# Graph attention layer with residual, normalization and a small per-node network

A Trainium2 kernel in Tile, and a series of changes to it. Each change is traced through the code, then its result is given.

The first part walks over node tiles: ScalarE gathers row statistics through `stats`, TensorE forms `pt[t]` from split operands, and VectorE, ScalarE and GpSimd turn it into `u`, `tr[k]` and the head sums that go to `T`. Statistics are finished per set of tiles by the generator `deviations`, which writes `rstd` and, for sets from `late` on, a small tile `s3` that is transposed into `ps`, copied into `sT` and used as the left operand of a bias matmul with `bT`. Two generators, `chain` and `work`, are advanced by `next` calls between the other instructions, so the trip number decides where their steps stand in each engine's stream. The small PSUM pool `nq` has one buffer per tag, and Tile's dependencies and slot releases order the engines. Later parts gather rows per edge, sum messages per node, add the residual and run the per-node network, with a slower path under `tc.If(flag > 0)`.

## The inputs

The reference program's inputs, by name, type and shape:

~~~text
x: float32 [6250, 512]
src: int32 [100000]
dst: int32 [100000]
edge_attr_8: float32 [100000, 8]
L0_gnn_W: float32 [512, 512]
L0_gnn_b: float32 [512]
L0_gnn_w_att_src: float32 [8, 64]
L0_gnn_w_att_dst: float32 [8, 64]
L0_ffn_Wa: float32 [3, 160, 160]
L0_ffn_ba: float32 [3, 160]
L0_ffn_Ws: float32 [3, 160, 160]
L0_ffn_bs: float32 [3, 160]
~~~

## The kernel

This version passes the check below. Parts that the changes do not touch are left out, as marked.

~~~python
import math
from types import SimpleNamespace
import numpy as np
import concourse.bass as bass
import concourse.tile as tile
from concourse import mybir
from concourse.bass import ds
F32 = mybir.dt.float32
F32R = mybir.dt.float32r
BF16 = mybir.dt.bfloat16
I32 = mybir.dt.int32
AF = mybir.ActivationFunctionType
ALU = mybir.AluOpType
AX = mybir.AxisListType
SP_ONLY = [mybir.EngineType.SP]
IN_RANGE = "edge endpoints are node numbers"
P = 128
D = 512
HEADS = 8
HD = 64
HW_ = HD + 1
ROW = HEADS * HW_
CPW = 3
WE = CPW * P
SPAN = 64
RING = 48
EPS = 1e-5
FAR = 99999
NEG = -1.0e30
MAGIC = 12582912.0
RANGE = 80.0
RB = 7
EARLY = (4,7)
PB = 4
MARGIN = 1.6
ACT_HEADS = 2
GBUFS = 7
AB = 8
LATE = 5
TAIL = (2, 2)
NEAR = 0.1
YIELD = 0.5
SEM = 0.15
DMA = (0.7, 1.2)
LAG = (0, 0, 10, 12, 18)
RW = 2
SPLIT = ((0, 0), (0, 1), (0, 2), (1, 0), (1, 1), (2, 0))
NF = 6 * len(SPLIT)
FREE = ()
class Plan:
    def __init__(self, n, e):
# ... lines 52 to 58 left out
        self.count = [self.W0, self.NW - self.W0]
        self.TB = TB = min(int(min(n, n * (self.W0 * WE / e) ** 2)) // P, NT - 1)
        self.span = [[], []]
        for g in range(self.NG):
            for k in range(2):
                i = self.window(g, k)
                if i is None:
                    self.span[k].append(SPAN)
                else:
                    rows = n * (min((i + 1) * WE, e) ** 2 - (i * WE) ** 2) / e**2
                    self.span[k].append(min(math.ceil(rows + 2 * math.sqrt(rows + 1)) + 2, SPAN))
        self.first = [np.cumsum([0] + [r - 1 for r in rows]) for rows in self.span]
        self.covers = self.first[0][-1] >= (TB + 1) * P and self.first[1][-1] >= (NT - TB) * P
        def group_of(t, s):
            w = math.sqrt(min((t + 1 - s) * P, n) / n) * e / WE
            g = math.ceil(w + MARGIN) if s == 0 else self.NW - 1 - math.floor(w - MARGIN)
            return min(max(int(g), 0), self.NG - 1)
        self.ready = {}
        for t in range(NT):
# ... lines 78 to 80 left out
        for c in TAIL if NT > 2 * PB else []:
            sizes.insert(0, c)
            k -= c
        while k > 0:
            sizes.insert(0, min(PB, k))
            k -= PB
        self.batches, i = [], 0
        for c in sizes:
            self.batches.append(order[i : i + c])
            i += c
    def window(self, g, s):
        return (g if s == 0 else self.NW - 1 - g) if 0 <= g < self.count[s] else None
    def late(self, b):
        return min(self.ready[t] for t in self.batches[b]) >= self.NG - LATE and len(self.batches[b]) <= CPW
    def ring_windows(self, g):
        age = [(g - k // 2) % (P // 2) for k in range(P)]
        return [self.window(g - a, k % 2) if a < RING else None for k, a in enumerate(age)]
def host_arrays(plan, x, src, dst, attr, W, b, wsrc, wdst, Wa, ba, Ws, bs):
    c = np.ascontiguousarray
    f = np.float32
    N, E, NT, NP, NCH, NW = plan.N, plan.E, plan.NT, plan.NP, plan.NCH, plan.NW
    A = {}
# ... lines 103 to 117 left out
    for g in range(plan.NG):
        for k in range(2):
            w = plan.window(g, k)
            for q in range(CPW):
                cho.append(w * CPW + q if w is not None and w * CPW + q < NCH else -1)
    cho = np.array(cho)
    good = cho >= 0
    NC = len(cho)
    def chunks(a, fill):
        o = np.full((NC,) + a.shape[1:], fill, a.dtype)
        o[good] = a[cho[good]]
        return o
# ... lines 130 to 141 left out
    LW = plan.LW = 4 * -(-(2 * plan.NG) // 4)
# ... lines 143 to 219 left out
    K = np.zeros((P, 478), f)
# ... lines 221 to 225 left out
    K[:, 257:321] = np.tile(16 - np.arange(16), 4)
# ... lines 227 to 235 left out
    return A
def bc(ap, shape):
    return ap.to_broadcast(shape)
def rsqrt_steps(nc, pool, v, n, out):
    i = pool.tile([P, n], I32, name="rs_i")
    t = pool.tile([P, n], F32, name="rs_t")
# ... lines 242 to 246 left out
    for k in range(3):
# ... lines 248 to 253 left out
        y = out
def run_all(steps):
    for _ in steps:
        pass
class Thread:
    def __init__(self, rank, begin, make, end, order):
        self.rank, self.begin, self.make, self.end, self.order = rank, begin, make, end, order
        self.steps = None
class Scheduler:
    def __init__(self):
        self.free = dict.fromkeys("VPASG", 0.0)
        self.done = {}
        self.threads = []
        self.queue = 0.0
    def add(self, rank, begin, make, end=None, order=()):
        self.threads.append(Thread(rank, begin, make, end, order))
# ... lines 270 to 281 left out
    def ready(self, th):
        t = th.t0
        for a in th.after:
            d = th.own if a is None or isinstance(a, str) else self.done
            if a not in d:
                return None
            t = max(t, d[a])
        return t
    def run(self):
        while self.threads:
            for th in list(self.threads):
                if th.steps is None and all(b in self.done for b in th.begin + th.order):
                    th.t0 = th.last = max((self.done[b] for b in th.begin), default=0.0)
                    th.own = {None: th.t0}
                    th.steps = th.make()
                    self.advance(th)
            best = None
            for e in "GVPAS":
                c = [(max(self.free[e], r), th) for th in self.threads if th.steps is not None and th.engine == e
                     for r in (self.ready(th),) if r is not None]
                if not c:
                    continue
                first = min(t for t, _ in c)
                t, th = min((x for x in c if x[0] <= first + NEAR), key=lambda x: (x[1].rank, x[0]))
                t, th = min((x for x in c if x[0] <= t + YIELD * th.cost), key=lambda x: (x[1].rank, x[0]))
                if best is None or t < best[0]:
                    best = (t, th)
# ... lines 309 to 311 left out
            if isinstance(th.delay, tuple):
                self.queue = max(self.queue, end + DMA[0]) + th.delay[0] / 360e3
                end = self.queue + DMA[1]
            else:
                end += th.delay
            th.last = max(th.last, end)
            th.own[None] = end if None in th.after else max(th.own[None], end)
            if isinstance(th.name, str):
                th.own[th.name] = end
# ... lines 321 to 323 left out
class Banks:
    def __init__(self, pool, n, sched=None):
        self.pool, self.n, self.sched = pool, n, sched
        self.taken, self.number, self.read = 0, {}, {}
        self.update()
    def update(self):
        if self.sched is not None:
            t = 0.0
            for m in (1, 2):
                k = self.taken - self.n + m - 1
                t = None if t is None else max(t, self.read[k]) if k in self.read else t if k < 0 else None
                if t is None:
                    self.sched.done.pop(("bank", m), None)
                else:
                    self.sched.done[("bank", m)] = t
    def take(self):
        t = self.pool.tile([P, D], F32, name="bank")
        self.number[id(t)] = (self.taken, t)
        self.taken += 1
        self.update()
        return t
    def free(self, t):
        k, _ = self.number.pop(id(t))
        if self.sched is not None:
            self.read[k] = self.sched.now + SEM
            self.update()
def program(tc, plan, x, xT, src_l, dst_l, dnx_l, attr_l, src_e, dst_e, attr_e, anchor, low, high,
            cov, lo_q, ready, need, W, vec, l0, l1, l2, fb0, fb1, fb2, const, out):
    nc = tc.nc
    N, NT, NP, NCH, NG = plan.N, plan.NT, plan.NP, plan.NCH, plan.NG
    NC, LW, TB = 2 * CPW * NG, plan.LW, plan.TB
    PSUM = bass.MemoryType.PSUM
    dram = tc.alloc_tile_pool(name="dram", bufs=1, space=bass.MemoryType.DRAM)
    cp = tc.alloc_tile_pool(name="cp", bufs=1)
    T = dram.tile([NP, ROW], F32, name="T")
    EDM = dram.tile([2 * NP + 2 * SPAN, 48], BF16, name="EDM")
    AGG = [dram.tile([NP + P, ROW], F32, name="AGG0"), dram.tile([NP + P, ROW], F32, name="AGG1")]
    ks = cp.tile([P, 478], F32, name="ks")
# ... lines 362 to 370 left out
    src_sb = cp.tile([P, NC], I32, name="src_sb")
    lreg = cp.tile([1, LW], I32, name="lreg")
    dloc = cp.tile([P, NC], F32, name="dloc")
    dlb = cp.tile([P, NC], BF16, name="dlb")
    loq = cp.tile([P, NT], F32, name="loq")
    narrow = cp.tile([P, 1], F32, name="narrow")
    idb = cp.tile([P, P], BF16, name="idb")
    bad = cp.tile([1, 8], F32, name="bad")
    ones = cp.tile([P, P], F32, name="ones")
    mxb = cp.tile([P, 16], F32, name="mxb")
    ES = cp.tile([P, NT, HEADS], F32, name="ES")
    EV = cp.tile([P, NT, 16], F32, name="EV")
    E3 = cp.tile([P, NT, 3, 16], BF16, name="E3")
    w0 = cp.tile([NF, 5 * P], BF16, name="w0")
    w1 = cp.tile([P, 2 * P + 64 + 5 * P], F32, name="w1")
    w2 = cp.tile([P, 2 * P], F32, name="w2")
    q0 = cp.tile([P, 5], F32, name="q0")
    q1 = cp.tile([P, 5], F32, name="q1")
    q2 = cp.tile([P, 1], F32, name="q2")
    with tc.tile_pool(name="n1", bufs=1) as n1, tc.tile_pool(name="n2", bufs=2) as n2, \
            tc.tile_pool(name="n3", bufs=3) as n3, tc.tile_pool(name="n4", bufs=4) as n4, \
            tc.tile_pool(name="np", bufs=5, space=PSUM) as npp, \
            tc.tile_pool(name="nq", bufs=1, space=PSUM) as nq, tc.manual_schedule():
        xv = x.rearrange("(p t) d -> p t d", t=NT)
        Tv = T.rearrange("(p t) d -> p t d", t=NT)
        LEAD = RB + 3
        xr, xt, xs, pt, tr, s3s = {}, {}, {}, {}, {}, {}
        nm = n1.tile([P, NT], F32, name="nm")
        ssq = n1.tile([P, NT], F32, name="ssq")
        var = n1.tile([P, NT], F32, name="var")
        rstd = n1.tile([P, NT], F32, name="rstd")
        waste = n1.tile([P, D], F32, name="waste")
        starts = [0, EARLY[0]]
        while starts[-1] < NT:
            starts.append(starts[-1] + (RB if len(starts) > 2 else EARLY[1]))
        late = sum(EARLY)
        def load_x(t):
            if t < NT:
                xr[t] = n4.tile([P, D], F32, name="xr")
                nc.sync.dma_start(xr[t], xv[:, t, :])
        def load_xT(t):
            if t < NT:
                xt[t] = n4.tile([P, D], F32, name="xt")
                nc.sync.dma_start(xt[t], xT[t])
        def stats(t):
            if t < NT:
                nc.scalar.activation(waste, xr[t], AF.Copy, scale=-1.0 / D, accum_out=nm[:, t : t + 1])
                nc.scalar.activation(waste, xr[t], AF.Square, bias=nm[:, t : t + 1], accum_out=ssq[:, t : t + 1])
        def upper(t, e):
            if t < NT:
                xs[t] = [n3.tile([P, D], F32R, name=f"x{k}") for k in range(2)]
                if e is nc.scalar:
                    e.activation(xs[t][0], xt[t], AF.Copy)
                else:
                    e.tensor_copy(xs[t][0], xt[t])
        def lower(t):
            if t < NT:
                e = nc.gpsimd if t >= late and t % 4 == 1 else nc.vector
                e.tensor_tensor(out=xs[t][1], in0=xt[t], in1=xs[t][0], op=ALU.subtract)
        def deviations(t0):
            n = min(NT, starts[starts.index(t0) + 1]) - t0
            c = slice(t0, t0 + n)
            yield
            nc.vector.tensor_scalar(var[:, c], ssq[:, c], 1.0 / D, EPS, op0=ALU.mult, op1=ALU.add)
            yield from rsqrt_steps(nc, n2, var[:, c], n, rstd[:, c])
            if t0 < late:
                return
            sg = n2.tile([P, RB], F32, name="sg")
            s1 = n2.tile([P, RB], F32R, name="s1")
            s3 = n2.tile([P, RB, 3], F32, name="s3")
            yield
            nc.vector.tensor_tensor(out=sg[:, :n], in0=var[:, c], in1=rstd[:, c], op=ALU.mult)
            yield
            nc.vector.tensor_copy(s1[:, :n], sg[:, :n])
            yield
            nc.vector.tensor_copy(s3[:, :n, 0:2], bc(s1[:, :n, None], [P, n, 2]))
            yield
            nc.vector.tensor_tensor(out=s3[:, :n, 2:3], in0=sg[:, :n, None], in1=s1[:, :n, None], op=ALU.subtract)
            s3s[t0] = s3[:, :n, :].rearrange("p t k -> p (t k)")
        nc.vector.memset(ones, 1.0)
        nc.scalar.activation(waste[:, 0:1], ones[:, 0:1], AF.Copy)
        wts = []
        for oc in range(4):
            wts.append(n1.tile([P, D], F32, name=f"wt{oc}"))
# ... lines 455 to 457 left out
        vb = n1.tile([P, 3 * D], F32, name="vb")
# ... lines 459 to 464 left out
        sT = [n1.tile([P // 2, P], F32, name=f"sT{k}") for k in range(2)]
        for a in sT:
            nc.vector.memset(a, 0.0)
        sT = [a.bitcast(F32R) for a in sT]
        zr = n1.tile([P, ROW], F32, name="zr")
        nc.gpsimd.memset(zr, 0.0)
        z = n1.tile([P, 48], BF16, name="z")
        nc.gpsimd.memset(z, 0.0)
        bT = n1.tile([P // 2, RB, D], F32, name="bT")
        nc.gpsimd.memset(bT, 0.0)
        WT = [n1.tile([P, 4, D], F32R, name=f"WT{k}") for k in range(2)]
        ms = n1.tile([P, 4], F32, name="ms")
        def center(oc):
            nc.scalar.activation(waste, wts[oc], AF.Copy, scale=-1.0 / D, accum_out=ms[:, oc : oc + 1])
            nc.vector.tensor_scalar(wts[oc], wts[oc], ms[:, oc : oc + 1], None, op0=ALU.add)
        def turn(oc):
            p_ = npp.tile([P, D], F32, name="pt")
# ... lines 482 to 484 left out
            o = [w[:, :, oc * P : (oc + 1) * P] for w in WT]
            nc.scalar.activation(o[0], pv_, AF.Copy)
            nc.vector.tensor_tensor(out=o[1], in0=pv_, in1=o[0], op=ALU.subtract)
        center(0)
# ... lines 489 to 497 left out
        b0 = n1.tile([h, D], F32R, name="b0")
        b1 = n1.tile([h, D], F32, name="b1")
        def bias_steps():
            yield
            nc.vector.tensor_copy(b0, vb[:h, 0:D])
            yield
            nc.vector.tensor_tensor(out=b1, in0=vb[:h, 0:D], in1=b0, op=ALU.subtract)
            yield
            nc.vector.tensor_scalar(b1, b1, halves[:h, 1:2], None, op0=ALU.mult)
            yield
            nc.vector.scalar_tensor_tensor(b1, b0, halves[:h, 0:1], b1, op0=ALU.mult, op1=ALU.add)
        for t in range(EARLY[0]):
            stats(t)
            load_x(t + 4)
        for _ in deviations(0):
            pass
        loi = n1.tile([1, LW], I32, name="loi")
        lon = n1.tile([1, LW], I32, name="lon")
        low_ = n1.tile([1, LW], I32, name="low")
        cvi = n1.tile([1, 2, LW], I32, name="cvi")
        ti = n1.tile([P, NC], I32, name="ti")
        tj = n1.tile([P, NC], I32, name="tj")
        lob = n1.tile([P, LW], I32, name="lob")
        lqi = n1.tile([P, NT], I32, name="lqi")
        nr = ready.shape[1] // 2
        rd = n1.tile([1, 2, nr], I32, name="rd")
        nd = n1.tile([1, 2, nr], F32, name="nd")
        v = n1.tile([P, NC], F32, name="v")
        vs = n1.tile([P, 1], F32, name="vs")
        sp = n1.tile([1, LW], F32, name="sp")
        df = n1.tile([1, 2, nr], F32, name="df")
        bx = n1.tile([1, 2], F32, name="bx")
        cf = n1.tile([1, LW], F32, name="cf")
        w0f = n1.tile([NF, 5 * P], F32, name="w0f")
        w0p = n1.tile([NF, 5 * P], BF16, name="w0p")
        w0s = n1.tile([NF, 5 * P], F32, name="w0s")
        aux = [(bT[3 * r : 3 * r + 3, r, :], b1[3 * r : 3 * r + 3, :]) for r in range(RB)]
        bT = bT.bitcast(F32R)
        aux += [
# ... lines 537 to 541 left out
        for k, rows in ((0, range(0, TB * P + 1, P)), (1, range(SPAN, SPAN + (NT - TB) * P, P))):
            for r in rows if not plan.covers else sorted({rows[0], rows[-1]}):
                aux.append((AGG[k][r : r + P, :], zr))
        def index_steps():
            yield
            nc.vector.tensor_tensor(out=sp, in0=lon, in1=low_, op=ALU.subtract)
            nc.vector.tensor_tensor(out=sp, in0=sp, in1=cvi[:, 1, :], op=ALU.is_gt)
            yield
            nc.vector.tensor_reduce(out=bad[:, 1:2], in_=sp, axis=AX.X, op=ALU.add)
            nc.vector.tensor_tensor(out=df[:, 0, :], in0=rd[:, 0, :], in1=nd[:, 0, :], op=ALU.is_lt)
            nc.vector.tensor_tensor(out=df[:, 1, :], in0=rd[:, 1, :], in1=nd[:, 1, :], op=ALU.is_ge)
            yield
            nc.vector.tensor_reduce(out=bad[:, 2:3], in_=df.rearrange("p k n -> p (k n)"), axis=AX.X, op=ALU.add)
            yield
            nc.vector.tensor_tensor(out=v, in0=tj, in1=ti, op=ALU.is_lt)
            yield
            nc.vector.tensor_reduce(out=vs, in_=v, axis=AX.X, op=ALU.add)
            yield
            yield
            pv = nq.tile([P, D], F32, name="pv")
            nc.tensor.matmul(pv[0:1, 0:1], vs, ones[:, 0:1], start=True, stop=True)
            yield
            nc.vector.tensor_copy(bad[:, 0:1], pv[0:1, 0:1])
            nc.vector.tensor_tensor(
                out=dloc.rearrange("p (w c) -> p w c", c=CPW), in0=ti.rearrange("p (w c) -> p w c", c=CPW),
                in1=bc(lob[:, : 2 * NG, None], [P, 2 * NG, CPW]), op=ALU.subtract)
            yield
            nc.vector.tensor_reduce(out=bx[:, 0:1], in_=bad[:, 0:3], axis=AX.X, op=ALU.add)
            nc.vector.tensor_scalar(bx[:, 1:2], bx[:, 0:1], 1.0, None, op0=ALU.min)
            yield
            yield
            nc.tensor.matmul(pv[:, 1:2], ones[0:1, :], bx[:, 1:2], start=True, stop=True)
            yield
            nc.vector.tensor_scalar(narrow, pv[:, 1:2], -1.0, 1.0, op0=ALU.mult, op1=ALU.add)
            nc.vector.tensor_copy(dlb, dloc)
            nc.vector.tensor_copy(loq, lqi)
            yield
            lv, lrv = (a.rearrange("p (g k) -> p g k", k=2) for a in (loi, sp))
            nc.vector.tensor_scalar(lrv[:, :, 0:1], lv[:, :, 0:1], (TB + 1) * P - 1, None, op0=ALU.min)
            nc.vector.tensor_scalar(lrv[:, :, 1:2], lv[:, :, 1:2], TB * P, 0, op0=ALU.subtract, op1=ALU.max)
            yield
            nc.vector.tensor_tensor(out=cf, in0=cvi[:, 0, :], in1=sp, op=ALU.subtract)
            yield
            nc.vector.scalar_tensor_tensor(lreg, cf, bx[:, 1:2], sp, op0=ALU.mult, op1=ALU.add)
            for k in range(3):
                yield
                nc.vector.tensor_copy(w0p, w0f)
                if k < 2:
                    nc.vector.tensor_tensor(out=w0f, in0=w0f, in1=w0p, op=ALU.subtract)
                yield
                if k == 0:
                    nc.vector.tensor_scalar(w0s, w0p, part[:NF, 0:1], None, op0=ALU.mult)
                else:
                    nc.vector.scalar_tensor_tensor(w0s, w0p, part[:NF, k : k + 1], w0s, op0=ALU.mult, op1=ALU.add)
            yield
            nc.vector.tensor_copy(w0, w0s)
        work = index_steps()
        chain = bias_steps()
        m01, seen, nxt = {}, EARLY[0] - 1, EARLY[0]
        for t in range(NT + 3):
            if t >= 2:
                for _ in range(2):
                    if aux:
                        o, i_ = aux.pop(0)
                        nc.sync.dma_start(o, i_)
            t0 = max(a for a in starts if a <= t)
            if t < NT:
                pt[t] = npp.tile([P, D], F32, name="pt")
                steps = [(xs[t][a][:, kc * P : (kc + 1) * P], WT[b][:, kc, :]) for kc in range(4) for a, b in ((0, 0), (0, 1), (1, 0))]
                if t >= late:
                    steps.append((sT[starts.index(t0) % 2], bT[:, t - t0, :]))
                for i, (l, r) in enumerate(steps):
                    nc.tensor.matmul(pt[t], l, r, start=(i == 0), stop=(i == len(steps) - 1))
            if t + 1 in s3s:
                s3 = s3s.pop(t + 1)
                ps = nq.tile([P, D], F32, name="pq")
                nc.tensor.transpose(ps[: s3.shape[1], :P], s3, ident)
            load_xT(t + 4)
            k = t - 1
            if 0 <= k < NT:
                u = n2.tile([P, D], F32, name="u")
                uv = u.rearrange("p (h d) -> p h d", h=HEADS)
                tr[k] = n4.tile([P, HEADS, HW_], F32, name="tr")
                if k < late:
                    nc.vector.scalar_tensor_tensor(u, pt[k], rstd[:, k : k + 1], vb[:, 0:D], op0=ALU.mult, op1=ALU.add)
                else:
                    nc.scalar.activation(u, pt[k], AF.Copy, scale=rstd[:, k : k + 1])
                nc.vector.scalar_tensor_tensor(tr[k][:, :, 0:HD], uv, 0.2, uv, op0=ALU.mult, op1=ALU.max)
            upper(t + 2, nc.scalar)
            next(chain, None)
            lower(t + 2)
            while seen < min(t + LEAD, 2 * t + EARLY[0] + 1, NT + RB):
                seen += 1
                stats(seen)
                load_x(seen + 4)
            if t == 1:
                run_all(chain)
            if nxt < NT and seen + 1 >= starts[starts.index(nxt) + 1]:
                run_all(chain)
                chain = deviations(nxt)
                nxt = starts[starts.index(nxt) + 1]
            j = t - 2
            red = [(tr[j][:, :, HD], m01[j][0]), (EV[:, j, 0:HEADS], m01[j][1])] if 0 <= j < NT else []
            if red:
                next(chain, None)
                nc.vector.tensor_reduce(out=red[0][0], in_=red[0][1], axis=AX.X, op=ALU.add)
                next(chain, None)
            if 0 <= k < NT:
                m01[k] = []
                for q in range(2):
                    m = n2.tile([P, HEADS, HD], F32, name=f"m{q}")
                    wv = vb[:, (q + 1) * D : (q + 2) * D].rearrange("p (h d) -> p h d", h=HEADS)
                    (nc.gpsimd if k < NT - 1 else nc.vector).tensor_tensor(out=m, in0=tr[k][:, :, 0:HD], in1=wv, op=ALU.mult)
                    m01[k].append(m)
            if red:
                nc.sync.dma_start(Tv[:, j, :], tr[j].rearrange("p h d -> p (h d)"))
                nc.vector.tensor_reduce(out=red[1][0], in_=red[1][1], axis=AX.X, op=ALU.add)
                next(chain, None)
            if 0 <= t - 3 < NT:
                nc.scalar.activation(ES[:, t - 3, :, None], tr[t - 3][:, :, HD : HW_], AF.Copy)
            if t >= 8 and (t % 2 == 0 or t > 30):
                next(work, None)
            next(chain, None)
            if t + 1 in starts[2:] and t + 1 < NT:
                nc.vector.tensor_copy(sT[starts.index(t + 1) % 2][: s3.shape[1], :], ps[: s3.shape[1], :P])
            if t + (1 if t < EARLY[0] else 2) in starts:
                run_all(chain)
        for o, i_ in aux:
            nc.sync.dma_start(o, i_)
        run_all(work)
        mm = n1.tile([P, 16], F32, name="mm")
        esv = ES.rearrange("p t h -> p h t")
        nc.vector.tensor_reduce(out=mm[:, 0:8], in_=esv, axis=AX.X, op=ALU.max)
        nc.vector.tensor_reduce(out=mm[:, 8:16], in_=esv, axis=AX.X, op=ALU.min)
        nc.vector.tensor_scalar(mm[:, 8:16], mm[:, 8:16], -1.0, None, op0=ALU.mult)
        pm = nq.tile([P, D], F32, name="pq")
        nc.tensor.transpose(pm[:16, :P], mm, ident)
        mc = n1.tile([16, 1], F32, name="mc")
        nc.vector.tensor_reduce(out=mc, in_=pm[:16, :P], axis=AX.X, op=ALU.max)
        mcb = n1.tile([16, P], F32, name="mcb")
        nc.vector.tensor_scalar(mcb, ones[:16, :], mc, None, op0=ALU.mult)
        pb = nq.tile([P, D], F32, name="pq")
        nc.tensor.matmul(pb[:, 0:16], mcb, ident[:16, :16], start=True, stop=True)
        nc.vector.tensor_copy(mxb, pb[:, 0:16])
    nc.vector.tensor_tensor(out=EV[:, :, 8:16], in0=EV[:, :, 0:8], in1=bc(mxb[:, None, 0:8], [P, NT, 8]), op=ALU.add)
    nc.vector.scalar_tensor_tensor(EV[:, :, 8:16], EV[:, :, 8:16], 0.2, EV[:, :, 8:16], op0=ALU.mult, op1=ALU.max)
    for k in range(3):
        nc.vector.tensor_copy(E3[:, :, k, :], EV)
# ... lines 690 to 692 left out
    sr = cp.tile([1, 8], F32, name="sr")
# ... lines 694 to 697 left out
    def residual(ag, xs, rs, nm, ssq):
        agv = ag.rearrange("p (h d) -> p h d", h=HEADS)
        yield "V", 0.07
        nc.vector.tensor_scalar(rs, agv[:, :, HD], 1e-37, None, op0=ALU.max)
        yield "V", 0.12
        nc.vector.reciprocal(rs, rs)
        yield "V", 0.6
        nc.vector.tensor_tensor(out=agv[:, :, 0:HD], in0=agv[:, :, 0:HD], in1=bc(rs[:, :, None], [P, HEADS, HD]), op=ALU.mult)
        yield "V", 0.6
        xv_ = xs.rearrange("p (h d) -> p h d", h=HEADS)
        nc.vector.tensor_tensor(out=xv_, in0=xv_, in1=agv[:, :, 0:HD], op=ALU.add)
        yield "A", 0.61
        nc.scalar.activation(ag[:, 0:D], xs, AF.Copy, scale=-1.0 / D, accum_out=nm)
        yield "A", 0.71
        nc.scalar.activation(ag[:, 0:D], xs, AF.Square, bias=nm, accum_out=ssq)
    def features(nt, p1, p2, banks, xs, nm, ssq, F, got):
        X2 = p1.tile([P, nt, 112], F32, name="X2")
        var = p1.tile([P, nt], F32, name="var2")
        rstd = p1.tile([P, nt], F32, name="rstd2")
        nmr = p2.tile([P, nt], F32, name="nmr")
        sc = p2.tile([P, nt], F32, name="sc")
# ... lines 719 to 729 left out
        V = p1.tile([P, nt, 4, 16], F32, name="V")
        mx = p1.tile([P, nt, 4], F32, name="mx")
        ft = p1.tile([P, nt, 4], F32, name="ft")
        gk = p1.tile([P, nt, 3], F32, name="gk")
        mk = p2.tile([P, nt, 2], F32, name="mk")
        ac = p2.tile([P, nt, 1], F32, name="ac")
# ... lines 736 to 738 left out
        FT = p1.tile([P, nt, len(SPLIT), 6], BF16, name="FT")
        cuts = [[i for i, (a, _) in enumerate(SPLIT) if a == k] for k in range(3)]
        yield "V", 0.2, FREE
        nc.vector.memset(FT, 0.0)
        yield "V", 0.34, ("V",), "max"
        nc.vector.tensor_reduce(out=mx, in_=V, axis=AX.X, op=ALU.max)
        for k, c in enumerate(cuts):
            yield "V", 0.1, ("x2",) if k == 0 else ("cut",), "cut"
            nc.vector.tensor_copy(FT[:, :, c[0] : c[-1] + 1, 4:6], bc(X2[:, :, None, 105:107], [P, nt, len(c), 2]))
            if k == 0:
                yield "V", 0.08, ("max",), "max"
                nc.vector.tensor_scalar(ft, mx, 0.0, 16.0, op0=ALU.is_gt, op1=ALU.mult)
            if k < 2:
                yield "V", 0.1, ("cut",), "cut"
                nc.vector.tensor_tensor(out=X2[:, :, 105:107], in0=X2[:, :, 105:107], in1=FT[:, :, c[0], 4:6], op=ALU.subtract)
            if k == 0:
                yield "V", 0.1, ("max",), "max"
                c = cuts[0]
                nc.vector.tensor_tensor(out=FT[:, :, c[0] : c[-1] + 1, 0:4], in0=bc(ft[:, :, None, :], [P, nt, len(c), 4]),
                                        in1=bc(mx[:, :, None, :], [P, nt, len(c), 4]), op=ALU.subtract)
        yield "P", 0.11 * nt, ("max", "cut", ("bank", 1)), "pf"
        bank = banks.take()
        pf = bank.bitcast(BF16)
        for i in range(nt):
            nc.tensor.transpose(pf[:NF, i * P : (i + 1) * P], FT[:, i].rearrange("p c f -> p (c f)"), idb)
        yield "A", 0.55, ("pf",), "F"
        nc.scalar.activation(F[:, : nt * P], pf[:NF, : nt * P], AF.Copy)
        banks.free(bank)
        yield "V", 0.07, ("x2",), "mk"
# ... lines 768 to 777 left out
    def normed(nt, xs, nmr, sc):
        for i in range(nt):
            yield "A", 0.71, FREE
            nc.scalar.activation(xs[:, i, :], xs[:, i, :], AF.Identity, bias=nmr[:, i : i + 1], scale=sc[:, i : i + 1])
    def ffn(sched, rank, key, begin, b, p1, hp, banks):
        nt = b.nt
        n = nt * P
        us, ua = nt / 4 * 0.86, nt / 4 * 0.57
        ps, H = {}, []
        def step(name):
            return ("ffn", key, name)
        def first(q):
            ps[q] = banks.take()
            nc.tensor.matmul(ps[q][:, :n], w0[:, q * P : (q + 1) * P], b.F[:, :n], start=True, stop=True)
# ... lines 792 to 809 left out
        def products():
            H.extend(hp.tile([P, 5, n], F32, name=f"H{k}") for k in range(2))
# ... lines 812 to 831 left out
        def relus():
# ... lines 833 to 838 left out
            ps["yt"] = yt = p1.tile([P, n], F32, name="yt")
            nc.scalar.activation(yt, ps["y"][:, :n], AF.Identity, bias=q2)
            banks.free(ps["y"])
        def changes():
            (mk, ac), O = b.marks, b.xs
            y = p1.tile([P, nt, 3], F32, name="y")
            y2 = p1.tile([P, nt, 3], F32, name="y2")
            oh = p1.tile([P, nt, 2, 16], F32, name="oh")
# ... lines 847 to 873 left out
    with tc.tile_pool(name="gp", bufs=GBUFS) as gp, tc.tile_pool(name="sp2", bufs=2) as sp2, tc.tile_pool(name="ep", bufs=1) as ep, \
            tc.tile_pool(name="fp", bufs=1) as fp, tc.tile_pool(name="f2", bufs=2) as f2, tc.tile_pool(name="hp", bufs=1) as hp, \
            tc.tile_pool(name="pA", bufs=1, space=PSUM) as pA, tc.tile_pool(name="pL", bufs=1, space=PSUM) as pL, \
            tc.tile_pool(name="pB", bufs=5, space=PSUM) as pB, tc.manual_schedule():
        ring = ep.tile([P, ROW], F32, name="ring")
        nc.vector.memset(ring, 0.0)
        FF = []
        for r in range(2):
            FF.append(ep.tile([NF, PB * P], BF16, name=f"F{r}"))
        NR = 5
        EB = []
        for r in range(NR):
            eb = ep.tile([P, 2, 48], BF16, name=f"eb{r}")
# ... lines 887 to 889 left out
        LX = pL.tile([P, D], F32, name="LX")
        L = LX.bitcast(BF16)[:, 0:WE]
        X = LX[:, WE // 2 : WE // 2 + CPW * 32].rearrange("p (c w k) -> p c w k", w=2, k=16)
        AA = pA.tile([P, 2, D], F32, name="A")
        A = AA[:, :, :H2]
        HV = HEADS - ACT_HEADS
        lo_vals = {}
        attrs = {}
        class Group:
# ... lines 899 to 907 left out
            def gather(self, w, j):
                if (w, j) == (0, 0):
                    self.G = gp.tile([P, 2 * CPW, ROW], F32, name="G")
                    self.Gv = self.G.rearrange("p (w c) (h d) -> p w c h d", w=2, h=HEADS)
                c = self.c0 + w * CPW + j
                nc.gpsimd.indirect_dma_start(out=self.G[:, w * CPW + j, :], out_offset=None, in_=T[:, :],
                                             in_offset=bass.IndirectOffsetOnAxis(ap=src_sb[:, c : c + 1], axis=0))
            def attributes(self):
                k = 2 * CPW * HEADS
                n = min(AB, NG - self.g)
                a = attrs[self.g // AB] = sp2.tile([P, AB * k], F32, name="at")
                nc.sync.dma_start(a[:, : n * k], attr_l[:, self.g * k : (self.g + n) * k])
# ... lines 920 to 929 left out
            def spread(self):
                for w in range(2):
                    for c in range(CPW):
                        k = self.c0 + w * CPW + c
                        nc.tensor.transpose(L[64 * w : 64 * w + 64, c * P : (c + 1) * P], bc(dlb[:, k : k + 1], [P, SPAN]), idb,
                                            tile_position=(0, 64 * w))
            def select_rows(self):
                self.ST = sp2.tile([P, WE], BF16, name="ST")
                nc.vector.tensor_scalar(self.ST, L, pmod, None, op0=ALU.is_equal)
            def expand(self):
                eb = EB[self.g % NR]
                for c in range(CPW):
                    for part in range(3):
                        nc.tensor.matmul(X[:, c], self.ST[:, c * P : (c + 1) * P], eb[:, :, 16 * part : 16 * part + 16],
                                         start=(part == 0), stop=(part == 2))
            def parts(self):
                if self.whole:
                    return [(slice(0, 2), slice(0, CPW))]
                return [(slice(w, w + 1), slice(0, n)) for w, n in enumerate(self.per) if n]
            def scores(self, k):
                if k == 0:
                    self.Z = sp2.tile([P, 2, CPW, HEADS], F32, name="Z")
                Xv = X.rearrange("p c w k -> p w c k")
                for w, c in self.parts():
                    Z = self.Z[:, w, c, :]
# ... lines 955 to 960 left out
            def exps(self):
                for w, c in self.parts():
                    nc.scalar.activation(self.Gv[:, w, c, :, HD], self.Z[:, w, c, :], AF.Exp, scale=narrow)
            def weights(self):
                self.Wt = sp2.tile([P, 2, CPW, HEADS], F32, name="Wt")
                k = self.g % AB * 2 * CPW * HEADS
                at = attrs[self.g // AB][:, k : k + 2 * CPW * HEADS].rearrange("p (w c h) -> p w c h", w=2, h=HEADS)
                for w, c in self.parts():
                    nc.vector.tensor_tensor(out=self.Wt[:, w, c, :], in0=self.Gv[:, w, c, :, HD], in1=at[:, w, c, :], op=ALU.mult)
            def select_edges(self):
                c0 = self.c0
                self.S = sp2.tile([P, 2 * CPW, SPAN], F32, name="S")
                dl = dloc[:, c0 : c0 + 6].rearrange("p (w c) -> p w c", w=2)
                nc.vector.tensor_tensor(out=self.S.rearrange("p (w c) j -> p w c j", w=2), in0=bc(dl[:, :, :, None], [P, 2, CPW, SPAN]),
                                        in1=bc(cmap[:, :, None, :], [P, 2, CPW, SPAN]), op=ALU.is_equal)
# ... lines 976 to 987 left out
            def sums(self, c):
                for h in range(2):
                    for w in range(self.nw):
                        if c < self.per[w]:
                            nc.tensor.matmul(A[64 * w : 64 * w + 64, h, :], self.S[:, 3 * w + c, :],
                                             self.G[:, 3 * w + c, H2 * h : H2 * h + H2], start=(c == 0), stop=(c == self.per[w] - 1),
                                             tile_position=(0, 64 * w), skip_group_check=True)
            def evacuate(self):
                self.R = sp2.tile([P, 2, H2], F32, name="R", bufs=RW + 1)
                k = 64 * self.nw
                nc.scalar.activation(self.R[:k], A[:k], AF.Copy)
            def write_ring(self):
                Rf = self.R.rearrange("p a b -> p (a b)")
                kr = (2 * self.g) % P
                nc.sync.dma_start(ring[kr : kr + self.nw, :], Rf[63 : 63 + self.nw, :])
            def write(self, w):
                g, Rf = self.g, self.R.rearrange("p a b -> p (a b)")
                r = plan.span[w][g]
                r0, r1 = (0, r - 1) if w == 0 else (SPAN + 1 - r, SPAN)
                nc.sync.dma_start(AGG[w][ds(lo_vals[2 * g + w] + (1 - w + r0), r1 - r0), :], Rf[64 * w + r0 : 64 * w + r1, :])
# ... lines 1008 to 1012 left out
        def label(kind, g):
            return (kind, g) if g >= 0 else before
        both = ep.tile([P, ROW], F32, name="both")
        def gather(q):
            for w in range(2):
                for j in range(q.per[w]):
                    yield "G", 1.04, (), ("G", q.g) if (w, j) == q.last else None, (4 * P * ROW,)
                    q.gather(w, j)
        def edm(q):
            if q.g % AB == 0:
                yield "S", 0.45, (label("W", q.g - AB - 1),), ("at", q.g // AB), (4 * P * AB * 2 * CPW * HEADS,)
                q.attributes()
            yield "S", 0.75 * q.nw, (), ("E", q.g), (2 * SPAN * 96,)
            q.edm()
# ... lines 1027 to 1047 left out
        def edges(q):
            yield "V", 0.47, (label("A", q.g - 2),), ("S", q.g)
            q.select_edges()
        def messages(q):
            for w in range(q.nw):
                yield "A", 0.24 * q.per[w] * ACT_HEADS, (("W", q.g),), ("mA", q.g, w)
                q.messages("A", w)
# ... lines 1055 to 1083 left out
        class Batch:
            def __init__(self, bi):
                self.bi, self.ts = bi, plan.batches[bi]
                self.nt = len(self.ts)
            def buffers(self):
                self.rs = f2.tile([P, self.nt, HEADS], F32, name="rs", bufs=3)
                self.st = f2.tile([P, 2, self.nt], F32, name="st2", bufs=3)
                if plan.late(self.bi):
                    G = gp.tile([P, 2 * CPW, ROW], F32, name="G").rearrange("p c r -> p (c r)")
                    self.ag, self.xs = (G[:, k * CPW * ROW :][:, : self.nt * r].rearrange("p (t r) -> p t r", r=r) for k, r in enumerate((ROW, D)))
                else:
                    self.ag = f2.tile([P, self.nt, ROW], F32, name="ag")
                    self.xs = f2.tile([P, self.nt, D], F32, name="xs", bufs=3)
# ... lines 1097 to 1109 left out
            def heads(self, i):
                t = self.ts[i]
                Q = f2.tile([P, P], F32, name="Q")
# ... lines 1113 to 1127 left out
            def residual(self, i):
                return residual(self.ag[:, i, :], self.xs[:, i, :], self.rs[:, i, :], self.st[:, 0, i : i + 1], self.st[:, 1, i : i + 1])
            def first(self):
                def got(*a):
                    self.norm = a
                    sched.done[("norm", self.bi)] = sched.now
                self.F = FF[self.bi % 2]
                self.marks = yield from features(self.nt, fp, f2, banks, self.xs, self.st[:, 0], self.st[:, 1], self.F, got)
            def store(self):
                for i, t in enumerate(self.ts):
                    yield "S", 0.45, (), None, (4 * D * P,)
                    nc.sync.dma_start(out[t * P : (t + 1) * P, :], self.xs[:, i, :])
# ... lines 1140 to 1162 left out
    bs_ = cp.tile([1, 1], F32, name="bs_")
    bi_ = cp.tile([1, 1], I32, name="bi_")
# ... lines 1165 to 1168 left out
    with tc.If(flag > 0):
        with tc.tile_pool(name="s1", bufs=1) as s1, tc.tile_pool(name="sP", bufs=1, space=PSUM) as sP, \
                tc.tile_pool(name="sF", bufs=2, space=PSUM) as sF:
            base = s1.tile([P, 1], F32, name="base")
            nc.vector.memset(base, 0.0)
            def edge_scores(j):
                si = s1.tile([P, 1], I32, name="si")
                di = s1.tile([P, 1], I32, name="di")
                nc.sync.dma_start(si, src_e[ds(j, 1)].rearrange("a p c -> (a p) c"))
                nc.sync.dma_start(di, dst_e[ds(j, 1)].rearrange("a p c -> (a p) c"))
                dc = s1.tile([P, 1], I32, name="dc")
                nc.vector.tensor_scalar(dc, di, N - 1, SPAN, op0=ALU.min, op1=ALU.add)
                G = s1.tile([P, ROW], F32, name="sG")
                EG = s1.tile([P, 3, 16], BF16, name="sEG")
# ... lines 1183 to 1187 left out
                e = s1.tile([P, 8], F32, name="se")
# ... lines 1189 to 1192 left out
                dl = s1.tile([P, 1], F32, name="sdl")
                nc.vector.tensor_tensor(out=dl, in0=di, in1=base, op=ALU.subtract)
                S = s1.tile([P, P], F32, name="sS")
                nc.vector.tensor_scalar(S, iota, dl, None, op0=ALU.is_equal)
                pt = sP.tile([P, D], F32, name="spt")
                nc.tensor.transpose(pt[:, :P], S, ident)
                ST = s1.tile([P, P], F32, name="sST")
                nc.vector.tensor_copy(ST, pt[:, :P])
                return G, Gv, e, S, ST
            with tc.For_i(0, NT, 1) as t:
                m = s1.tile([P, 8], F32, name="sm")
                acc = s1.tile([P, 1, ROW], F32, name="sacc")
                nc.vector.memset(m, NEG)
                nc.vector.memset(acc, 0.0)
                with tc.For_i(0, NCH, 1) as j:
                    G, Gv, e, S, ST = edge_scores(j)
                    ng = s1.tile([P, P], F32, name="sng")
                    nc.vector.tensor_scalar(ng, ST, 1.0, -NEG, op0=ALU.subtract, op1=ALU.mult)
                    for h4 in range(2):
                        Rr = s1.tile([P, 4, P], F32, name="sRr")
                        nc.vector.tensor_tensor(out=Rr, in0=bc(ident[:, None, :], [P, 4, P]),
                                                in1=bc(e[:, 4 * h4 : 4 * h4 + 4, None], [P, 4, P]), op=ALU.mult)
                        pe = sP.tile([P, D], F32, name="spe")
# ... lines 1216 to 1218 left out
                        mr = s1.tile([P, 4], F32, name="smr")
                        nc.vector.tensor_reduce(out=mr, in_=Rr, axis=AX.X, op=ALU.max)
                        nc.vector.tensor_tensor(out=m[:, 4 * h4 : 4 * h4 + 4], in0=m[:, 4 * h4 : 4 * h4 + 4], in1=mr, op=ALU.max)
                with tc.For_i(0, NCH, 1) as j:
                    G, Gv, e, S, ST = edge_scores(j)
                    at = s1.tile([P, 8], F32, name="sat")
                    nc.sync.dma_start(at, attr_e[ds(j, 1)].rearrange("a p c -> (a p) c"))
                    pe = sP.tile([P, D], F32, name="spe")
# ... lines 1227 to 1232 left out
                    for h in range(2):
                        pa = sP.tile([P, D], F32, name="spe")
                        nc.tensor.matmul(pa[:, :H2], S, G[:, H2 * h : H2 * h + H2], start=True, stop=True)
                        nc.vector.tensor_tensor(out=acc[:, 0, H2 * h : H2 * h + H2], in0=acc[:, 0, H2 * h : H2 * h + H2], in1=pa[:, :H2], op=ALU.add)
                xs = s1.tile([P, 1, D], F32, name="sxs")
                nc.sync.dma_start(xs[:, 0, :], x[ds(t * P, P), :])
                rs = s1.tile([P, HEADS], F32, name="srs")
                st = s1.tile([P, 2], F32, name="sst")
                b = SimpleNamespace(nt=1, xs=xs, F=s1.tile([NF, P], BF16, name="sF1"))
                sched = Scheduler()
                banks = Banks(sF, 2, sched)
                def first():
                    b.marks = yield from features(1, s1, s1, banks, xs, st[:, 0:1], st[:, 1:2], b.F, lambda *a: setattr(b, "norm", a))
# ... lines 1246 to 1254 left out
def kernel(x, src, dst, edge_attr_8, L0_gnn_W, L0_gnn_b, L0_gnn_w_att_src, L0_gnn_w_att_dst,
# ... lines 1256 to 1264 left out
    for name, a in arrays.items():
        a = np.ascontiguousarray(a)
        feed[f"in_{name}_dram"] = a
        args[name] = nc.dram_tensor(f"in_{name}_dram", a.shape, mybir.dt.from_np(a.dtype), kind="ExternalInput").ap()
    args["out"] = nc.dram_tensor("out_0_dram", (plan.NP, D), F32, kind="ExternalOutput").ap()
# ... lines 1270 to 1274 left out
~~~

## The check

Each version is built for the chip and then run in the instruction-level simulator with its race detector on. The run must end, and the outputs must be finite and agree with the reference within bounds. A version can fail by a data race (a PSUM bank conflict among them), a semaphore race, a deadlock, NaN or inf, wrong values, a read of memory that it has not written, or a refusal by the build. The simulator fills memory that was never written with NaN and refuses most reads of bytes that still belong to an earlier tile. Tile gives a tile its slot at its first write; tiles of one tag take their slots in the order in which the code first writes them, while other ready work may be reordered; a deadlock over slots is found when the kernel is built.

## Change 1, to the kernel above

~~~diff
--- before.py
+++ after.py
@@ -556,9 +556,7 @@
             nc.vector.tensor_tensor(out=v, in0=tj, in1=ti, op=ALU.is_lt)
             yield
             nc.vector.tensor_reduce(out=vs, in_=v, axis=AX.X, op=ALU.add)
-            yield
-            yield
-            pv = nq.tile([P, D], F32, name="pv")
+            pv = nq.tile([P, D], F32, name="pq")
             nc.tensor.matmul(pv[0:1, 0:1], vs, ones[:, 0:1], start=True, stop=True)
             yield
             nc.vector.tensor_copy(bad[:, 0:1], pv[0:1, 0:1])
@@ -568,8 +566,6 @@
             yield
             nc.vector.tensor_reduce(out=bx[:, 0:1], in_=bad[:, 0:3], axis=AX.X, op=ALU.add)
             nc.vector.tensor_scalar(bx[:, 1:2], bx[:, 0:1], 1.0, None, op0=ALU.min)
-            yield
-            yield
             nc.tensor.matmul(pv[:, 1:2], ones[0:1, :], bx[:, 1:2], start=True, stop=True)
             yield
             nc.vector.tensor_scalar(narrow, pv[:, 1:2], -1.0, 1.0, op0=ALU.mult, op1=ALU.add)
~~~

The change puts `pv` under the tag `pq`, which `ps` also uses in the one-buffer pool `nq`, and removes four yields from `index_steps`. Two things are to be checked: whether every earlier `ps` is copied into `sT` before the first matmul into `pv`, and whether the read of `pv` into `narrow` can finish before the next `ps` transpose needs the slot.

The sets start at 0, 4, 11, 18, 25 and every seventh tile after, so a `ps` transpose stands at t = 10, 17, 24 and so on. `next(work, None)` runs on even t from 8. Its sixth call, at t = 18, reduces `vs` and issues the first matmul into `pv`. The `ps` of t = 17 is copied into `sT` at the end of trip 17, and `pv` takes the slot after that reader, so no set is lost.

Calls seven, eight and nine fall at t = 20, 22 and 24: the copy into `bad[:, 0:1]`, the second matmul, the read into `narrow`. The transpose of trip 24 stands ahead of call nine, so TensorE waits there for the one `pq` slot.

On VectorE, call nine precedes that trip's copy into `sT`. What leads up to it uses `pt[23]`, `m01[22]` and `xs[26]`, whose buffers were last read by the matmuls of trip 23. None of it needs TensorE past the transpose. The read into `narrow` completes, the slot is released, the transpose runs and the copy follows.

Verdict: it passes the check.

Result: the version passed the check.

## Change 2, to the kernel above

~~~diff
--- before.py
+++ after.py
@@ -651,21 +651,16 @@
                 for q in range(2):
                     m = n2.tile([P, HEADS, HD], F32, name=f"m{q}")
                     wv = vb[:, (q + 1) * D : (q + 2) * D].rearrange("p (h d) -> p h d", h=HEADS)
-                    (nc.gpsimd if k < NT - 1 else nc.vector).tensor_tensor(out=m, in0=tr[k][:, :, 0:HD], in1=wv, op=ALU.mult)
+                    nc.gpsimd.tensor_tensor(out=m, in0=tr[k][:, :, 0:HD], in1=wv, op=ALU.mult)
                     m01[k].append(m)
             if red:
                 nc.sync.dma_start(Tv[:, j, :], tr[j].rearrange("p h d -> p (h d)"))
                 nc.vector.tensor_reduce(out=red[1][0], in_=red[1][1], axis=AX.X, op=ALU.add)
                 next(chain, None)
-            if 0 <= t - 3 < NT:
-                nc.scalar.activation(ES[:, t - 3, :, None], tr[t - 3][:, :, HD : HW_], AF.Copy)
+                nc.scalar.activation(ES[:, j, :, None], tr[j][:, :, HD : HW_], AF.Copy)
             if t >= 8 and (t % 2 == 0 or t > 30):
                 next(work, None)
             next(chain, None)
-            if t + 1 in starts[2:] and t + 1 < NT:
-                nc.vector.tensor_copy(sT[starts.index(t + 1) % 2][: s3.shape[1], :], ps[: s3.shape[1], :P])
-            if t + (1 if t < EARLY[0] else 2) in starts:
-                run_all(chain)
         for o, i_ in aux:
             nc.sync.dma_start(o, i_)
         run_all(work)
~~~

The change puts all `m` products on `nc.gpsimd`, copies `ES` from `tr[j]` one iteration earlier, and deletes the copy into `sT` and the last `run_all(chain)` in the loop. Two things are to be checked: whether `sT` holds the set's `s3` when the bias matmul with `bT` reads it, and whether `deviations` has written each `rstd` column before `u` is computed from it.

The two tiles of `sT` are set by `nc.vector.memset(a, 0.0)` before the loop. The sets that need them, 11, 18, 25 and on, get their `s3` only from chains made inside the loop. The deleted `nc.vector.tensor_copy` carried `ps` into `sT`. The loop body is printed whole, and it now names `sT` only in `steps.append((sT[starts.index(t0) % 2], bT[:, t - t0, :]))`. For every tile from `late` = 11 the bias matmul therefore multiplies `bT` by zeros. There `u` is `nc.scalar.activation(u, pt[k], AF.Copy, scale=rstd[:, k : k + 1])`, with no `vb[:, 0:D]` term, so the bias is missing from `u`.

The deleted `run_all(chain)` completed set 4 in trip 3. Now nine `next(chain, None)` calls, four in trip 3 and five in trip 4, stand before `u` reads column 4 in trip 5. That removes a guarantee for the set from 4 to 10. The zero `sT` needs no count of steps and affects every tile from 11.

`tr[k]`, the head sums and the rows sent to `Tv` are built from that `u`, so the outputs are wrong.

Verdict: it gives wrong values.

Result: the version gave wrong values.

~~~text
output 0 (6250, 512): relative error 3.951e-02 (under 2e-2 is asked for); farthest at (1097, 240): 2.9297103881835938 for 0.6956714391708374
~~~

## Change 3, to the kernel above

This one passes the check and is taken as given; later changes start from it.

~~~diff
--- before.py
+++ after.py
@@ -30,7 +30,7 @@
 MAGIC = 12582912.0
 RANGE = 80.0
 RB = 7
-EARLY = (4,7)
+SETS = (3,5,2)
 PB = 4
 MARGIN = 1.6
 ACT_HEADS = 2
@@ -400,10 +400,10 @@
         var = n1.tile([P, NT], F32, name="var")
         rstd = n1.tile([P, NT], F32, name="rstd")
         waste = n1.tile([P, D], F32, name="waste")
-        starts = [0, EARLY[0]]
+        starts = [0]
         while starts[-1] < NT:
-            starts.append(starts[-1] + (RB if len(starts) > 2 else EARLY[1]))
-        late = sum(EARLY)
+            starts.append(starts[-1] + (SETS[len(starts) - 1] if len(starts) <= len(SETS) else RB))
+        late = starts[2]
         def load_x(t):
             if t < NT:
                 xr[t] = n4.tile([P, D], F32, name="xr")
@@ -506,7 +506,7 @@
             nc.vector.tensor_scalar(b1, b1, halves[:h, 1:2], None, op0=ALU.mult)
             yield
             nc.vector.scalar_tensor_tensor(b1, b0, halves[:h, 0:1], b1, op0=ALU.mult, op1=ALU.add)
-        for t in range(EARLY[0]):
+        for t in range(SETS[0]):
             stats(t)
             load_x(t + 4)
         for _ in deviations(0):
@@ -597,7 +597,7 @@
             nc.vector.tensor_copy(w0, w0s)
         work = index_steps()
         chain = bias_steps()
-        m01, seen, nxt = {}, EARLY[0] - 1, EARLY[0]
+        m01, seen, nxt = {}, SETS[0] - 1, SETS[0]
         for t in range(NT + 3):
             if t >= 2:
                 for _ in range(2):
@@ -630,7 +630,7 @@
             upper(t + 2, nc.scalar)
             next(chain, None)
             lower(t + 2)
-            while seen < min(t + LEAD, 2 * t + EARLY[0] + 1, NT + RB):
+            while seen < min(t + LEAD, 2 * t + SETS[0] + 1, NT + RB):
                 seen += 1
                 stats(seen)
                 load_x(seen + 4)
@@ -664,7 +664,7 @@
             next(chain, None)
             if t + 1 in starts[2:] and t + 1 < NT:
                 nc.vector.tensor_copy(sT[starts.index(t + 1) % 2][: s3.shape[1], :], ps[: s3.shape[1], :P])
-            if t + (1 if t < EARLY[0] else 2) in starts:
+            if t + (1 if t < SETS[0] else 2) in starts:
                 run_all(chain)
         for o, i_ in aux:
             nc.sync.dma_start(o, i_)
~~~

## Change 4, on top of change 3

~~~diff
--- before.py
+++ after.py
@@ -556,9 +556,7 @@
             nc.vector.tensor_tensor(out=v, in0=tj, in1=ti, op=ALU.is_lt)
             yield
             nc.vector.tensor_reduce(out=vs, in_=v, axis=AX.X, op=ALU.add)
-            yield
-            yield
-            pv = nq.tile([P, D], F32, name="pv")
+            pv = nq.tile([P, D], F32, name="pq")
             nc.tensor.matmul(pv[0:1, 0:1], vs, ones[:, 0:1], start=True, stop=True)
             yield
             nc.vector.tensor_copy(bad[:, 0:1], pv[0:1, 0:1])
@@ -568,8 +566,6 @@
             yield
             nc.vector.tensor_reduce(out=bx[:, 0:1], in_=bad[:, 0:3], axis=AX.X, op=ALU.add)
             nc.vector.tensor_scalar(bx[:, 1:2], bx[:, 0:1], 1.0, None, op0=ALU.min)
-            yield
-            yield
             nc.tensor.matmul(pv[:, 1:2], ones[0:1, :], bx[:, 1:2], start=True, stop=True)
             yield
             nc.vector.tensor_scalar(narrow, pv[:, 1:2], -1.0, 1.0, op0=ALU.mult, op1=ALU.add)
~~~

The change gives `pv` the tag `pq` of the one-buffer pool `nq` and takes four yields out of `index_steps`, with set starts now from `SETS`. Two things are to be checked: whether no `ps` transpose is issued between the first matmul into `pv` and its read into `narrow`, and whether each earlier `ps` reaches `sT` before `pv` is first written.

`SETS` puts the starts at 0, 3, 8, 10, 17, 24, so `ps` transposes stand at t = 7, 9, 16 and 23. `next(work, None)` runs on even t from 8. Call six, at t = 18, issues the first matmul into `pv`; call seven, at 20, copies into `bad[:, 0:1]`; call eight, at 22, issues the second matmul; call nine, at 24, reads `pv[:, 1:2]` into `narrow`. The transpose of trip 23 falls between.

The `ps` of trip 16 is copied into `sT` at the end of that trip, two trips before `pv` is first written. That handover holds, and `pv` owns the slot from trip 18.

Tag `pq` in `nq` has one slot, held by `pv` until `narrow` has been computed. TensorE's transpose in trip 23 waits for it. The copy into `sT` that closes trip 23 waits on VectorE for that transpose. The read into `narrow` stands behind that copy on VectorE under `tc.manual_schedule()`, and the Trainium skill's PSUM page calls that queue strict FIFO. Each of the three waits for the next, so the slot is never released.

Verdict: it deadlocks.

Result: the version deadlocked.

~~~text
DeadlockException: Deadlock detected!
Tile pq_1245 (needed by I-1246, InstMatmult from kernel.py::614) is waiting for a slot of tag 'pq' (without tag= or offset=, a tile's tag is its name) of pool 'nq' (bufs=1); all of that tag's slots are held by pq_1059.
If the tiles on a line above must be live at the same time, raise bufs= for their tag or give some of them another tag.
  line 1266, in kernel: with tile.TileContext(nc) as tc:
~~~
